# A change to a kernel

A Trainium2 kernel in raw Bass. Each change is traced through the code before it is run; then its result is given, and at the end why.

## The inputs

From the reference program:

~~~python
kernel_name = 'mk_adj_ffn_d1_adj_r2_7227b1'
~~~

The reference program's inputs, by name, type and shape:

~~~text
x: float32 [1354, 256]
adj: float32 [1354, 1354]
L0_gnn_Wq: float32 [256, 256]
L0_gnn_bq: float32 [256]
L0_gnn_Wk: float32 [256, 256]
L0_gnn_bk: float32 [256]
L0_gnn_Wv: float32 [256, 256]
L0_gnn_bv: float32 [256]
L0_ffn_router_w: float32 [256, 8]
L0_ffn_router_b: float32 [8]
L0_ffn_w1: float32 [8, 256, 512]
L0_ffn_b1: float32 [8, 512]
L0_ffn_wg: float32 [8, 512, 512]
L0_ffn_bg: float32 [8, 512]
L0_ffn_wv: float32 [8, 512, 512]
L0_ffn_bv: float32 [8, 512]
L0_ffn_w2: float32 [8, 512, 256]
L0_ffn_b2: float32 [8, 256]
~~~

## The kernel

This version passes the check below. Parts that the changes do not touch are left out, as marked.

~~~python
from contextlib import ExitStack
import concourse.bass as bass
from concourse import mybir
P = 128
ALU = mybir.AluOpType
ACT = mybir.ActivationFunctionType
AX_X = mybir.AxisListType.X
F32 = mybir.dt.float32
F32R = mybir.dt.float32r
BF16 = mybir.dt.bfloat16
I32 = mybir.dt.int32
U32 = mybir.dt.uint32
# ... lines 13 to 20 left out
    for sem, value in waits:
# ... lines 22 to 33 left out
):
    N, D = x.shape
    E, _, H = w1.shape
    TOPK = 2
    TILES = -(-N // P)
    LAST = N - (TILES - 1) * P
    KD, KH = D // P, H // P
    REGION = TILES * P + P
    BLOCKS = (TOPK * N + E - 1 + E * (P - 1)) // P
    MATS = 2 * E
    SLOTS = 3
# ... lines 45 to 47 left out
    CLEAR = -(-BLOCKS // CLEARS)
# ... lines 49 to 51 left out
    SLOT = 2 * (C_SIZE + W2_SIZE)
    B_SIZES = [H, H, D]
# ... lines 54 to 60 stand in the diff
    GROUPS = [(g, min(PER, TILES - g)) for g in range(0, TILES, PER)]
    FIRST = 2
    FACTORS = [(0, 2 * PER), (2 * PER, TILES - 2 * PER)]
    SCALE = float(D) ** -0.5
    def width(t):
        return LAST if t == TILES - 1 else P
    def span(t, n):
        return slice(t * P, t * P + n)
    with ExitStack() as ctx:
        def sem(name):
            return ctx.enter_context(nc.semaphore(name))
        def at(row, i):
            return row[:, i:i + 1]
        def tile_of(buf, i, n):
            return buf[:n, bass.ds(i, 1), :].rearrange("p a n -> p (a n)")
        base, top = -(-nc.sbuf_base // 32) * 32, nc.sbuf_usable_end
# ... lines 77 to 79 left out
            def place(self, name, shape, dt=F32):
                size = 2 if dt == BF16 else 4
                for s in shape[1:]:
                    size *= s
                t = nc.alloc_sbuf_tensor_at(name, shape, dt, offset=self.at)
                self.at += -(-size // 32) * 32
                assert self.at <= self.end, (name, self.at, self.end)
                return t
        keep = Area(base, top)
        x1 = keep.place("x1", [P, TILES, D])
        xn2_all_at = keep.at
        xn2_all = keep.place("xn2_all", [P, TILES, D])
# ... lines 92 to 107 left out
        region_base = keep.place("region_base", [P, E])
        scores_all = keep.place("scores_all", [P, TILES, E])
        top8 = keep.place("top8", [P, E])
        hot_all = keep.place("hot_all", [P, TILES, TOPK, E])
        pos_all = keep.place("pos_all", [P, TILES, TOPK])
        posi_all = keep.place("posi_all", [P, TILES, TOPK], I32)
# ... lines 114 to 119 left out
        hot_place = keep.place("hot_place", [P, TOPK, E])
        mv = keep.place("mv", [P, TILES, 2])
        rs = keep.place("rs", [P, 6, TILES])
# ... lines 123 to 126 left out
        gate_e = keep.place("gate_e", [P, TILES, E])
        gate_s = keep.place("gate_s", [P, 3, TILES])
        gates = keep.place("gates", [P, TOPK, TILES])
        negmax = keep.place("negmax", [P, 2])
        rowmax = keep.place("rowmax", [P, 1])
        rowsum = keep.place("rowsum", [P, 1])
# ... lines 133 to 145 stand in the diff
        bqk = keep.place("bqk", [P, 2, KD])
# ... lines 147 to 150 left out
        over = keep.place("over", [P, E, TILES])
# ... lines 152 to 158 stand in the diff
        def place_raw(i):
            at_i = keep.at
            raw[i] = keep.place(f"raw{i}", [P, KH, H])
            lo[i] = Area(at_i, keep.at).place(f"lo{i}", [P, KH, H], F32R)
# ... lines 163 to 168 left out
        moe_at = keep.at
# ... lines 170 to 185 left out
        passed = Area(first_row_at, keep.at).place("passed", [P, 2, 32, E])
# ... lines 187 to 208 left out
        after = Area(att_at, keep.at)
# ... lines 210 to 213 left out
        xblk = moe.place("xblk", [P, ROWS, D])
# ... lines 215 to 218 left out
        picked = moe.place("picked", [P, TILES, TOPK, D])
        ysum = moe.place("ysum", [P, YSUMS, D])
        ps = ctx.enter_context(nc.psum_tensor("ps", [P, 8, BANK], F32))
        flat = ps[:, :, :].rearrange("p b n -> p (b n)")
        COMB, MIX, MISC, SPARE = 5, 6, 7, 4
        BANK_G, BANK_U, BANK_GT, BANK_Y, BANK_B = (0, 1), (2, 3), (4, 6), 5, 7
        def bank_of(i):
            if i < 4:
                return (SPARE, COMB, 3, COMB)[i]
            return COMB if i < DRAIN else (COMB, 0, 1, 2)[(i - DRAIN) % 4]
# ... lines 229 to 235 stand in the diff
        ys = nc.dram_tensor("expert_out", [BLOCKS * P, D], F32, kind="Internal").ap()
# ... lines 237 to 240 left out
        cleared = sem("cleared")
        zeros_set, consts = sem("zeros_set"), sem("consts")
# ... lines 243 to 264 left out
        ln2_step, rough_done, newton2 = sem("ln2_step"), sem("rough_done"), sem("newton2")
# ... lines 266 to 273 stand in the diff
        rows_cleared = sem("rows_cleared")
        rows_in = [sem(f"rows_in{i}") for i in range(ROWS)]
        prod_in = [sem(f"prod_in{i}") for i in range(SLOTS)]
        w2_in = [sem(f"w2_in{i}") for i in range(SLOTS)]
        prod_hi, prod_lo, w2_hi, w2_lo = sem("prod_hi"), sem("prod_lo"), sem("w2_hi"), sem("w2_lo")
        bT_mm, bT_hi, bT_lo = sem("bT_mm"), sem("bT_hi"), sem("bT_lo")
        g_mm, g_sum, silu_done = sem("g_mm"), sem("g_sum"), sem("silu_done")
# ... lines 281 to 296 stand in the diff
            var, y, tmp = ln2[:n, 0:1], ln2[:n, 1:2], ln2[:n, 2:3]
            wait_ge(rough_done, t + 1)
            engine.tensor_scalar(var, var, -0.5, None, ALU.mult).then_inc(newton2, 1)
            for i in range(3):
                wait_ge(newton2, NEWTON2 * t + 2 * i + 1)
                engine.tensor_scalar(tmp, y, y, var, ALU.mult, ALU.mult).then_inc(newton2, 1)
                wait_ge(newton2, NEWTON2 * t + 2 * i + 2)
                engine.tensor_scalar(y, tmp, 1.5, y, ALU.add, ALU.mult).then_inc(newton2, 1)
        def factors_of(g):
            t0, n = FACTORS[g]
            return [mv[:, t0:t0 + n, 0], mv[:, t0:t0 + n, 1]] + [rs[:, i, t0:t0 + n] for i in range(4)]
        def finish_factors(wait_ge, engine, g, queue):
            mean, _, var, y, tmp, shift = factors_of(g)
            count = 14 * g
            def step(ins):
# ... lines 312 to 314 left out
                wait_ge(newton1, count)
# ... lines 316 to 328 left out
        def _(sp):
# ... lines 330 to 384 left out
            def load_weights(e):
# ... lines 386 to 389 left out
                else:
                    for r in range(2):
                        sp.wait_ge(prod_out[r], out_count(4 * e + 2 + r))
                    sp.dma_start(landed[:, e % SLOTS, AT_LO:AT_LO + C_SIZE], products[e, :, :]
                                 ).then_inc(prod_in[e % SLOTS], 16)
            def load_down(e):
                sp.dma_start(landed[:, e % SLOTS, AT_LO2:AT_LO2 + W2_SIZE].rearrange("p (k n) -> p k n", n=D),
                             w2[e].rearrange("(k p) n -> p k n", p=P)).then_inc(w2_in[e % SLOTS], 16)
            def load_bias(e):
# ... lines 399 to 403 left out
                sp.dma_start(bias[:, e % B_SLOTS, :], biases[e:e + 1, :].broadcast_to([P, B_SIZE])
                             ).then_inc(bias_in, 16)
# ... lines 406 to 412 stand in the diff
                j = s + 1
# ... lines 414 to 423 left out
                if s < CLEARS:
                    part = slice(s * CLEAR * P, min(BLOCKS, (s + 1) * CLEAR) * P)
                    sp.dma_start(ys[part, :].rearrange("(b p) d -> p b d", p=P),
                                 zeros[:, :].rearrange("p (a d) -> p a d", a=1)
                                 .broadcast_to([P, (part.stop - part.start) // P, D])).then_inc(ys_cleared, 16)
# ... lines 429 to 442 left out
            store_bias_row(TILES + 3)
# ... lines 444 to 453 stand in the diff
            load_bias(1)
# ... lines 455 to 458 left out
            sp.wait_ge(tables_done, 1)
            for e in range(SLOTS, E):
                done = sp.value_load(table8[0:1, e:e + 1], min_val=1, max_val=BLOCKS)
# ... lines 462 to 474 left out
            sp.wait_ge(y_out, 16 * BLOCKS)
        @block.gpsimd
        def _(pool):
            G = nc.gpsimd
            G.memset(ident[:, :], 0.0).then_inc(zeros_set, 1)
            G.memset(tri[:, :], 1.0).then_inc(zeros_set, 1)
            G.memset(ones[:, :], 1.0).then_inc(zeros_set, 1)
            G.memset(ones_f[:, :], 1.0).then_inc(consts, 1)
            G.memset(zeros[:, :], 0.0).then_inc(consts, 1)
            G.memset(first_row[:, :], 0.0).then_inc(consts, 1)
            pool.wait_ge(zeros_set, 3)
            G.affine_select(out=ident[:, :], in_=ident[:, :], compare_op=ALU.not_equal, fill=1.0,
                            base=0, pattern=[[-1, P]], channel_multiplier=1).then_inc(consts, 1)
            G.affine_select(out=tri[:, :], in_=tri[:, :], compare_op=ALU.is_gt, fill=0.0,
                            base=0, pattern=[[1, P]], channel_multiplier=-1).then_inc(consts, 1)
# ... lines 490 to 501 stand in the diff
            G.affine_select(out=tiles_to[:, :, :], in_=tiles_to[:, :, :], compare_op=ALU.is_ge, fill=0.0,
                            base=0, pattern=[[1, TILES], [-1, TILES]], channel_multiplier=0
                            ).then_inc(consts, 1)
            G.affine_select(out=up_to[:, :, :], in_=up_to[:, :, :], compare_op=ALU.is_ge, fill=0.0,
                            base=0, pattern=[[1, E], [-1, E]], channel_multiplier=0).then_inc(consts, 1)
            def add_bv(t):
# ... lines 508 to 512 left out
                G.tensor_tensor(x1[:w, t, :], x1[:w, t, :], bv_row[:w, :], ALU.add).then_inc(bv_added, 1)
            def chunk_lo(j, k):
                G.tensor_tensor(lo[j % RAWS][:, k, :], raw[j % RAWS][:, k, :], r32(hi[j % HIS][:, k, :]),
                                ALU.subtract).then_inc(m_lo, 1)
            def sum_lo(j):
                pool.wait_ge(acc_hi_done, j + 1)
                G.tensor_tensor(acc_lo[j % ACCS][:, :], acc[j % ACCS][:, :], r32(acc_hi[j % 2][:, :]),
                                ALU.subtract).then_inc(acc_lo_done, 1)
# ... lines 521 to 525 left out
            def count_tile(t):
                pool.wait_ge(rank_mm, t + 1)
                pool.wait_ge(counted_done, t + 1)
# ... lines 529 to 545 stand in the diff
            finish_factors(pool.wait_ge, G, 1, pool)
# ... lines 547 to 562 left out
            for s in range(1, TILES + 1):
                if 0 <= s - 2:
                    newton(pool.wait_ge, G, s - 2, P)
# ... lines 566 to 581 left out
            def product_lo(e):
# ... lines 583 to 591 left out
                G.tensor_tensor(weights[:, e % SLOTS, AT_LO:AT_LO + C_SIZE],
                                landed[:, e % SLOTS, AT_LO:AT_LO + C_SIZE],
                                r32(weights[:, e % SLOTS, AT_HI:AT_HI + C_SIZE]), ALU.subtract).then_inc(prod_lo, 1)
            def down_lo(e):
                if e >= SLOTS:
                    pool.wait_ge(w2_in[e % SLOTS], 16 * (e // SLOTS + 1))
                    G.tensor_copy(weights[:, e % SLOTS, AT_HI2:AT_HI2 + W2_SIZE],
                                  landed[:, e % SLOTS, AT_LO2:AT_LO2 + W2_SIZE]).then_inc(w2_hi, 1)
                pool.wait_ge(w2_hi, e + 1)
                G.tensor_tensor(weights[:, e % SLOTS, AT_LO2:AT_LO2 + W2_SIZE],
                                landed[:, e % SLOTS, AT_LO2:AT_LO2 + W2_SIZE],
                                r32(weights[:, e % SLOTS, AT_HI2:AT_HI2 + W2_SIZE]), ALU.subtract).then_inc(w2_lo, 1)
            product_lo(0)
            pool.wait_ge(tables_done, 1)
# ... lines 606 to 609 left out
            def add_first(t):
                n = width(t)
                pool.wait_ge(gathered[t][0], 16)
                G.tensor_scalar(picked[:n, t, 0, :], picked[:n, t, 0, :], gates[:n, 0, t:t + 1], None, ALU.mult
# ... lines 614 to 620 stand in the diff
                        add_first(t - 3)
# ... lines 622 to 624 left out
                    done = pool.value_load(needs[0:1, k, t:t + 1], min_val=1, max_val=BLOCKS)
                    pool.wait_ge(y_out, 16 * done)
                    pool.sem_inc(pool_passed)
                    pool.indirect_dma_start(
                        out=picked[:n, t, k, :], out_offset=None, in_=ys,
                        in_offset=bass.IndirectOffsetOnAxis(ap=ypos_i[:n, t, k:k + 1], axis=0)
                    ).then_inc(gathered[t][k], 16)
        @block.scalar
        def _(act):
# ... lines 634 to 818 left out
            keep_product(2 * LATE + 2)
# ... lines 820 to 828 stand in the diff
                if b >= 2:
                    act.wait_ge(u_mm, b - 1)
                copy(bT[b % 2][0][:, :, :], by_k(ps[:, BANK_B, 0:D], KD)).then_inc(bT_hi, 1)
            keep_product(2 * MATS - 2)
# ... lines 833 to 843 stand in the diff
                    act.wait_ge(g_sum, s + 1)
# ... lines 845 to 847 left out
                if 0 <= s - 1 < BLOCKS:
# ... lines 849 to 852 left out
                if 0 <= s - 3 < BLOCKS:
                    b = s - 3
                    act.wait_ge(y_sum, b + 1)
# ... lines 856 to 863 stand in the diff
                    down_hi(2)
            for s in range(BLOCKS + 3):
                experts(s)
        @block.tensor
        def _(pe):
            def product(o, pairs, begins=True, ends=True):
                m = [(a[i], b[j]) for a, b in pairs for i, j in PASSES]
                for n, (a, b) in enumerate(m):
                    last = nc.tensor.matmul(o, a, b, start=begins and n == 0, stop=ends and n == len(m) - 1)
                return last
            def both(pair, *index):
                return [buf[index] for buf in pair]
            pe.wait_ge(consts, 6)
            pe.wait_ge(wv_in, 16)
            for k in range(KD):
                for m in range(KD):
                    last = nc.tensor.transpose(ps[:, 5, k * D + m * P:k * D + (m + 1) * P],
                                               wv_raw[:, m, k * P:(k + 1) * P], ident[:, :])
            last.then_inc(wvT_mm, 1)
# ... lines 883 to 888 left out
            for m in range(KD):
                for k in range(KD):
                    last = nc.tensor.matmul(ps[:, 4 + 2 * m, 0:VW], wq_raw[:, k, m * P:(m + 1) * P],
                                            wk_raw[:, k, :], start=k == 0, stop=k == KD - 1)
            last.then_inc(wqk_mm, 1)
            TURNED = 64
            def turn_biases():
# ... lines 896 to 899 left out
                for m in range(KD):
                    for k in range(KD):
                        last = nc.tensor.matmul(ps[:, 7, TURNED + m:TURNED + m + 1], wk_raw[:, k, m * P:(m + 1) * P],
                                                bqk[:, 0, k:k + 1], start=k == 0, stop=k == KD - 1)
                last.then_inc(small_mm, 1)
            def transpose_x(t):
# ... lines 906 to 911 left out
                for k in range(KD):
                    last = nc.tensor.transpose(ps[:, t % 2, k * P:k * P + w],
                                               xn2_all[:w, t, k * P:(k + 1) * P], ident[:w, :w])
                last.then_inc(xnT_done, 1)
            def turn_w1(e, r, bank):
                if r == 0:
                    pe.wait_ge(w1_in, 16 * (e + 1))
                for k in range(2):
                    for d in range(KD):
                        last = nc.tensor.transpose(ps[:, bank, k * D + d * P:k * D + (d + 1) * P],
# ... lines 922 to 928 left out
            def multiply(j, d, chunks=range(KH)):
# ... lines 930 to 932 left out
                last = product(ps[:, bank_of(2 * j + d), :],
# ... lines 934 to 1062 left out
            def turn_xn2(t):
# ... lines 1064 to 1067 left out
                for k in range(KD):
                    last = nc.tensor.transpose(ps[:, MISC, k * P:k * P + n], xn2_all[:n, t, k * P:(k + 1) * P],
# ... lines 1070 to 1128 left out
            def turn_rows(b):
# ... lines 1130 to 1134 left out
                for k in range(KD):
                    last = nc.tensor.transpose(ps[:, BANK_B, k * P:(k + 1) * P], xblk[:, b % ROWS, k * P:(k + 1) * P],
# ... lines 1137 to 1152 left out
            def part(e, c, n):
                return weights[:, bass.ds(e % SLOTS, 1), c:c + n].rearrange("p a n -> p (a n)")
            def against(o, stationary, e, ats, width, K):
                m = [(k, i, j) for k in range(K) for i, j in PASSES]
                for n, (k, i, j) in enumerate(m):
# ... lines 1158 to 1167 stand in the diff
                    if s >= 2:
                        pe.wait_ge(silu_done, s - 1)
# ... lines 1170 to 1175 stand in the diff
                    if s >= 2:
# ... lines 1177 to 1179 left out
                    against(ps[:, BANK_U[s % 2], :], bT[s % 2], e_gu, (AT_HI + KD * H, AT_LO + KD * H), H, KD
                            ).then_inc(u_mm, 1)
                if 0 <= s - 1 < BLOCKS:
                    b = s - 1
                    pe.wait_ge(gated_done, b + 1)
# ... lines 1185 to 1191 stand in the diff
                                                   gated[:, b % 2, k * P:(k + 1) * P], ident[:, :])
                    last.then_inc(gT_mm, 1)
                if 0 <= s - 2 < BLOCKS:
                    b = s - 2
                    pe.wait_ge(w2_lo, e_y + 1)
# ... lines 1197 to 1199 left out
                    against(ps[:, BANK_Y, 0:D], gT[b % 2], e_y, (AT_HI2, AT_LO2), D, KH).then_inc(y_mm, 1)
            for s in range(BLOCKS + 2):
                experts(s)
        @block.vector
        def _(dve):
            V = nc.vector
            def sub(o, a, b):
                return V.tensor_tensor(o, a, b, ALU.subtract)
            MAGIC = float(0x5f3759df)
            def rough_rsqrt(y, var):
                return V.tensor_scalar(y.bitcast(I32), var.bitcast(I32), -0.5, MAGIC, ALU.mult, ALU.add)
            V.memset(mv[:, :, :], 1.0).then_inc(mv_done, 1)
# ... lines 1212 to 1218 stand in the diff
                dve.wait_ge(x_in[g], 16 if t0 + n < TILES else 32)
# ... lines 1220 to 1226 left out
            def rough_factors(g):
                _, var, half, y, _, _ = factors_of(g)
                V.tensor_scalar(half, var, EPS, None, ALU.add).then_inc(rough1, 1)
                dve.wait_ge(rough1, 2 * g + 1)
                rough_rsqrt(y, half).then_inc(rough1, 1)
            def v_rows(t):
                w = width(t)
                dve.wait_ge(v_hi, t + 1)
                V.tensor_scalar(row_add[:w, t:t + 1], ps[:w, 2 + t % 2, D:D + 1], bqk_sum[:w, :], SCALE,
                                ALU.add, ALU.mult).then_inc(row_done, 1)
                sub(v[:w, t, 1, :], ps[:w, 2 + t % 2, 0:D], r32(v[:w, t, 0, :])).then_inc(v_lo, 1)
# ... lines 1238 to 1337 left out
            def choose(t):
# ... lines 1339 to 1357 left out
                wait(dve, counted_done, t)
                V.tensor_tensor(chosen[:n, t % 2, :], hot_all[:n, t, 0, :], hot_all[:n, t, 1, :], ALU.add
                                ).then_inc(chosen_done, 1)
            def place_first(t):
                n = width(t)
                bank = SPARE if t >= TILES - 3 else MISC
                dve.wait_ge(rank_mm, t + 1)
                if t == TILES - 1:
                    dve.wait_ge(total_mm, 1)
                V.tensor_tensor(place_in[:n, :], ps[:n, bank, 288:288 + E], region_base[:n, :], ALU.add
                                ).then_inc(rank_sum, 1)
            def place_rest(t):
                n = width(t)
# ... lines 1371 to 1380 stand in the diff
                place_rest(t)
            def add_mix(t):
# ... lines 1383 to 1386 left out
                V.scalar_tensor_tensor(x1[:n, t, :], ps[:n, MIX, 0:D], rowinv[:n, :], x1[:n, t, :],
                                       ALU.mult, ALU.add).then_inc(mix_sum, 1)
# ... lines 1389 to 1394 left out
                V.tensor_scalar(ln2[:n, 0:1], mv2[:n, 1:2], EPS, None, ALU.add).then_inc(ln2_step, 1)
# ... lines 1396 to 1441 left out
            def last_rest():
# ... lines 1443 to 1449 stand in the diff
            first_rest(2)
            w1_rest(1, 0, SPARE)
# ... lines 1452 to 1474 left out
            sub(acc_lo[(MATS - 1) % ACCS][:, :], acc[(MATS - 1) % ACCS][:, :], r32(acc_hi[(MATS - 1) % 2][:, :])
                ).then_inc(acc_lo_done, 1)
            steps = [0]
# ... lines 1478 to 1561 stand in the diff
                dve.wait_ge(part_added, 2 * t + 2)
                V.scalar_tensor_tensor(x1[:n, t, :], picked[:n, t, 1, :], gates[:n, 1, t:t + 1],
# ... lines 1564 to 1571 stand in the diff
                    V.tensor_tensor(ps[:, BANK_G[s % 2], :], ps[:, BANK_G[s % 2], :], bias_part(e_gu, 0), ALU.add
                                    ).then_inc(g_sum, 1)
                if s + 1 < BLOCKS:
# ... lines 1575 to 1580 stand in the diff
                                    ).then_inc(u_sum, 1)
                    dve.wait_ge(u_sum, s + 1)
                    dve.wait_ge(silu_done, s + 1)
                    if s >= 2:
# ... lines 1585 to 1595 stand in the diff
                    if b >= YSUMS:
                        dve.wait_ge(y_out, 16 * (b - YSUMS + 1))
                    V.tensor_tensor(ysum[:, b % YSUMS, :], ps[:, BANK_Y, 0:D], bias_part(e_y, 2), ALU.add
# ... lines 1599 to 1605 stand in the diff
        "L0_ffn_router_w", "L0_ffn_router_b", "L0_ffn_w1", "L0_ffn_b1", "L0_ffn_wg", "L0_ffn_bg",
        "L0_ffn_wv", "L0_ffn_bv", "L0_ffn_w2", "L0_ffn_b2"]
def kernel(**inputs):
# ... lines 1609 to 1613 left out
    for name in _INS:
        a = np.ascontiguousarray(inputs[name])
        arrays[f"in_{name}"] = a
        args.append(nc.dram_tensor(f"in_{name}", a.shape, mybir.dt.from_np(a.dtype), kind="ExternalInput").ap())
# ... lines 1618 to 1621 left out
~~~

## The check

Each version is built for the chip and then run in the instruction-level simulator with its race detector on. The run must end, and the outputs must be finite and agree with the reference within bounds. A version can fail by a data race, a semaphore race, a deadlock, NaN or inf, wrong values, a read of memory that it has not written, or a refusal by the build. The simulator fills memory that was never written with NaN and refuses most reads of bytes that still belong to an earlier tile.

## Change 1, to the kernel above

~~~diff
--- before.py
+++ after.py
@@ -54,7 +54,7 @@
     B_AT = [sum(B_SIZES[:i]) for i in range(3)]
     B_SIZE = sum(B_SIZES)
     B_SLOTS = 3
-    ROWS, YSUMS = 4, 3
+    ROWS, YSUMS = 6, 3
     VW = D + 2
     CHUNKS = [(c, min(BANK, N - c)) for c in range(0, N, BANK)]
     PER = BANK // P
@@ -133,13 +133,13 @@
         rowinv = keep.place("rowinv", [P, 1])
         count = keep.place("count", [P, 8, E])
         block_row = keep.place("block_row", [P, 32], I32)
-        step_experts = keep.place("step_experts", [P, BLOCKS + 4, 2], I32)
+        block_expert = keep.place("block_expert", [P, BLOCKS], I32)
+        until = keep.place("until", [P, TOPK, TILES, TILES])
         thresholds = keep.place("thresholds", [P, E, TILES])
         block_no = keep.place("block_no", [P, 32])
         up_to = keep.place("up_to", [P, E, E])
         tiles_to = keep.place("tiles_to", [P, TILES, TILES])
         late_hot = keep.place("late_hot", [P, TILES, TOPK], BF16)
-        rows_kept = keep.place("rows_kept", [P, TILES * TOPK])
         needs = keep.place("needs", [P, TOPK, TILES], I32)
         table8 = keep.place("table8", [P, E], I32)
         ypos_i = keep.place("ypos_i", [P, TILES, TOPK], I32)
@@ -152,7 +152,6 @@
         spread = keep.place("spread", [P, E, E])
         block_f = keep.place("block_f", [P, 3, 32])
         hot_delta = keep.place("hot_delta", [P, TILES * TOPK, E])
-        gate_h = keep.place("gate_h", [P, TILES, E])
         stats = keep.place("stats", [P, TILES, 6])
         comb_at = keep.at
         raw, hi, w1T, lo = [None] * RAWS, [None] * HIS, [None] * 2, [None] * RAWS
@@ -229,7 +228,7 @@
         def out_count(i):
             n = i // 2 + 1
             return 32 * n if n <= 2 else 64 + 16 * (n - 2)
-        xs = nc.dram_tensor("expert_rows", [E * REGION, D], F32, kind="Internal").ap()
+        xs = nc.dram_tensor("expert_rows", [P + E * REGION, D], F32, kind="Internal").ap()
         biases = nc.dram_tensor("biases", [E, B_SIZE], F32, kind="Internal").ap()
         products = nc.dram_tensor("products", [E, P, C_SIZE], F32, kind="Internal").ap()
         first_products = nc.dram_tensor("first_products", [P, 2 * C_SIZE], F32, kind="Internal").ap()
@@ -266,8 +265,8 @@
         xn2_done = sem("xn2_done")
         xn2T_mm, xn2T_done, router_mm = sem("xn2T_mm"), sem("xn2T_done"), sem("router_mm")
         rscore, routed, chosen_done = sem("rscore"), sem("routed"), sem("chosen_done")
-        rank_mm, rank_sum, rank_hot, pos_done, posi_done, counted_done = (
-            sem("rank_mm"), sem("rank_sum"), sem("rank_hot"), sem("pos_done"), sem("posi_done"),
+        rank_mm, rank_sum, placed_step, posi_done, counted_done = (
+            sem("rank_mm"), sem("rank_sum"), sem("placed_step"), sem("posi_done"),
             sem("counted_done"))
         scattered, total_mm, tab = sem("scattered"), sem("total_mm"), sem("tab")
         rows_done, experts_set, tables_done = sem("rows_done"), sem("experts_set"), sem("tables_done")
@@ -281,16 +280,12 @@
         u_mm, u_sum, gated_done = sem("u_mm"), sem("u_sum"), sem("gated_done")
         gT_mm, gT_hi, gT_lo = sem("gT_mm"), sem("gT_hi"), sem("gT_lo")
         y_mm, y_sum, y_out = sem("y_mm"), sem("y_sum"), sem("y_out")
-        gate_in, gate_exp = sem("gate_in"), sem("gate_exp")
+        gate_step = sem("gate_step")
         gathered = [[sem(f"gathered{t}_{k}") for k in range(TOPK)] for t in range(TILES)]
         part_added, added, result_out = sem("part_added"), sem("added"), sem("result_out")
         pool_passed, ys_cleared = sem("pool_passed"), sem("ys_cleared")
-        gathers_set = sem("gathers_set")
         def r32(ap):
             return ap.bitcast(F32)
-        def experts_of(engine, s):
-            return nc.values_load_multi_w_load_instructions(
-                step_experts[0:1, s + 2, :], engines=[engine], min_val=0, max_val=E - 1)[1]
         NEWTON2 = 7
         ROUTED = 7
         def newton(wait_ge, engine, t, n):
@@ -406,7 +401,7 @@
             def clear_rows(t):
                 if t > 0:
                     sp.wait_ge(rows_cleared, 16 * t)
-                sp.dma_start(xs.rearrange("(e c p) d -> p c e d", e=E, p=P)[:, t, :, :],
+                sp.dma_start(xs[P:, :].rearrange("(e c p) d -> p c e d", e=E, p=P)[:, t, :, :],
                              zeros[:, :].rearrange("p (a d) -> p a d", a=1).broadcast_to([P, E, D])
                              ).then_inc(rows_cleared, 16)
             for s in range(TILES + 1):
@@ -444,10 +439,10 @@
             store_product(2 * TILES + 6)
             store_product(2 * TILES + 7)
             sp.wait_ge(scattered, 16 * TOPK * TILES)
-            sp.dma_start(xblk[:, 0, :], xs[0:P, :]).then_inc(rows_in[0], 16)
+            sp.dma_start(xblk[:, 0, :], xs[P:2 * P, :]).then_inc(rows_in[0], 16)
             sp.wait_ge(rows_done, 1)
-            for i in range(1, 3):
-                row = sp.value_load(at(block_row[0:1, :], i), min_val=0, max_val=E * REGION - P)
+            for i in range(1, ROWS):
+                row = sp.value_load(at(block_row[0:1, :], i), min_val=P, max_val=E * REGION)
                 sp.dma_start(xblk[:, i, :], xs[bass.ds(row, P), :]).then_inc(rows_in[i], 16)
             load_weights(2)
             load_down(2)
@@ -490,12 +485,17 @@
             G.tensor_copy(ones_r[:, :], ones[:, :]).then_inc(consts, 1)
             G.iota(iota8[:, :], pattern=[[1, E]], base=0, channel_multiplier=0,
                    allow_small_or_imprecise_dtypes=True).then_inc(consts, 1)
-            G.iota(region_base[:, :], pattern=[[REGION, E]], base=0, channel_multiplier=0,
+            G.iota(region_base[:, :], pattern=[[REGION, E]], base=P, channel_multiplier=0,
                    allow_small_or_imprecise_dtypes=True).then_inc(consts, 1)
+            G.iota(posi_all[:, TILES - 1, :], pattern=[[REGION, TOPK]], base=P + TILES * P, channel_multiplier=1
+                   ).then_inc(consts, 1)
+            G.memset(xn2_all[:, TILES - 1, :], 0.0).then_inc(consts, 1)
             G.iota(thresholds[:, :, :], pattern=[[0, E], [P, TILES]], base=0, channel_multiplier=0,
                    allow_small_or_imprecise_dtypes=True).then_inc(consts, 1)
-            G.iota(block_no[:, :], pattern=[[1, 32]], base=0, channel_multiplier=0,
+            G.iota(block_no[:, :], pattern=[[1, 32]], base=1, channel_multiplier=0,
                    allow_small_or_imprecise_dtypes=True).then_inc(consts, 1)
+            pool.wait_ge(consts, 12)
+            G.memset(thresholds[:, :, 0:1], -1.0).then_inc(consts, 1)
             G.memset(up_to[:, :, :], 1.0).then_inc(zeros_set, 1)
             G.memset(tiles_to[:, :, :], 1.0).then_inc(zeros_set, 1)
             pool.wait_ge(zeros_set, 5)
@@ -529,17 +529,17 @@
                 G.tensor_tensor(counted[:width(t), :], counted[:width(t), :], chosen[:width(t), t % 2, :], ALU.add
                                 ).then_inc(counted_done, 1)
             def scatter(t):
-                n = width(t)
                 pool.wait_ge(rows_cleared, 16 * (t + 1))
                 pool.wait_ge(posi_done, t + 1)
                 for k in range(TOPK):
                     pool.indirect_dma_start(
-                        out=xs, out_offset=bass.IndirectOffsetOnAxis(ap=posi_all[:n, t, k:k + 1], axis=0),
-                        in_=xn2_all[:n, t, :], in_offset=None).then_inc(scattered, 16)
+                        out=xs, out_offset=bass.IndirectOffsetOnAxis(ap=posi_all[:, t, k:k + 1], axis=0),
+                        in_=xn2_all[:, t, :], in_offset=None).then_inc(scattered, 16)
             def x_rows(t):
                 w = width(t)
                 G.tensor_scalar(xn2_all[:w, t, :], x1[:w, t, :], rs[:w, 1, t:t + 1], rs[:w, 3, t:t + 1],
                                 ALU.mult, ALU.add).then_inc(xn_last_done, 1)
+            pool.wait_ge(consts, 15)
             pool.wait_ge(factors_done, 1)
             for t in range(FIRST, 2 * PER):
                 x_rows(t)
@@ -614,7 +614,6 @@
                                 ).then_inc(part_added, 1)
                 pool.wait_ge(part_added, 2 * t + 1)
                 G.tensor_tensor(x1[:n, t, :], x1[:n, t, :], picked[:n, t, 0, :], ALU.add).then_inc(part_added, 1)
-            pool.wait_ge(gathers_set, 1)
             for k in range(TOPK):
                 for t in range(TILES):
                     if k == 0 and t >= 3:
@@ -820,9 +819,8 @@
             down_hi(1)
             keep_product(2 * LATE + 3)
             def load_rows(b):
-                if b >= ROWS:
-                    act.wait_ge(bT_mm, b - ROWS + 1)
-                row = act.value_load(at(block_row[0:1, :], b), min_val=0, max_val=E * REGION - P)
+                act.wait_ge(bT_mm, b - ROWS + 1)
+                row = act.value_load(at(block_row[0:1, :], b), min_val=P, max_val=E * REGION)
                 act.dma_start(xblk[:, b % ROWS, :], xs[bass.ds(row, P), :]).then_inc(rows_in[b % ROWS], 16)
             def rows_hi(b):
                 act.wait_ge(bT_mm, b + 1)
@@ -833,11 +831,14 @@
             keep_bias_row(LATE + 2, MIX)
             rows_hi(0)
             keep_product(2 * MATS - 1)
-            act.wait_ge(gate_in, 1)
-            nc.scalar.activation(gate_e[:, :, :], gate_e[:, :, :], ACT.Exp).then_inc(gate_exp, 1)
+            act.wait_ge(gate_step, 1)
+            nc.scalar.activation(gate_e[:, :, :], gate_e[:, :, :], ACT.Exp).then_inc(gate_step, 1)
             act.wait_ge(ys_cleared, 16 * CLEARS)
+            act.wait_ge(rows_done, 1)
             act.wait_ge(scattered, 16 * TOPK * TILES)
             def experts(s):
+                if s + ROWS < BLOCKS:
+                    load_rows(s + ROWS)
                 if s + 1 < BLOCKS:
                     rows_hi(s + 1)
                 if 0 <= s < BLOCKS:
@@ -856,8 +857,6 @@
                     if b > 0:
                         act.wait_ge(y_out, 16 * b)
                     act.dma_start(ys[span(b, P), :], ysum[:, b % YSUMS, :]).then_inc(y_out, 16)
-                if s + 3 < BLOCKS:
-                    load_rows(s + 3)
                 if s == 1:
                     slot_hi(2)
                 if s == 2:
@@ -1158,10 +1157,14 @@
                     last = nc.tensor.matmul(o, stationary[i][:, k, :], part(e, ats[j] + k * width, width),
                                             start=n == 0, stop=n == len(m) - 1)
                 return last
+            expert = {0: 0}
+            def load_expert(s):
+                if s == 1:
+                    pe.wait_ge(experts_set, 1)
+                if 0 < s < BLOCKS:
+                    expert[s] = pe.value_load(at(block_expert[0:1, :], s), min_val=0, max_val=E - 1)
             def experts(s):
-                if s == 1:
-                    pe.wait_ge(experts_set, 2)
-                e_y, e_gu = experts_of(mybir.EngineType.PE, s) if s > 0 else (0, 0)
+                e_y, e_gu = expert.get(s - 2), expert.get(s)
                 if 0 <= s < BLOCKS:
                     pe.wait_ge(prod_lo, e_gu + 1)
                     pe.wait_ge(bT_lo, s + 1)
@@ -1170,6 +1173,7 @@
                     else:
                         pe.wait_ge(prod_done, 2 * MATS - 2 + 2 * s)
                     against(ps[:, BANK_G[s % 2], :], bT[s % 2], e_gu, (AT_HI, AT_LO), H, KD).then_inc(g_mm, 1)
+                    load_expert(s + 1)
                 if 0 <= s and s + 1 < BLOCKS:
                     turn_rows(s + 1)
                 if 0 <= s < BLOCKS:
@@ -1185,7 +1189,7 @@
                     if b >= 2:
                         pe.wait_ge(gT_lo, b - 1)
                     else:
-                        pe.wait_ge(experts_set, 2)
+                        pe.wait_ge(rows_done, 1)
                         pe.wait_ge(bias_row_done, MATS)
                     for k in range(KH):
                         last = nc.tensor.transpose(ps[:, BANK_GT[b % 2], k * P:(k + 1) * P],
@@ -1212,7 +1216,7 @@
             V.memset(counted[:, :], 0.0).then_inc(counted_done, 1)
             for buf in (scores_all, hot_all, pos_all):
                 V.memset(buf[:, TILES - 1], 0.0).then_inc(cleared, 1)
-            V.memset(step_experts[:, :, :], 0).then_inc(cleared, 1)
+            V.memset(block_expert[:, :], 0).then_inc(cleared, 1)
             V.memset(wk_raw[:, :, D + 1], 0.0).then_inc(cleared, 1)
             def statistics(g):
                 t0, n = GROUPS[g]
@@ -1371,10 +1375,10 @@
                 dve.wait_ge(rank_sum, t + 1)
                 V.tensor_tensor(hot_place[:n, :, :], hot_all[:n, t, :, :],
                                 place_in[:n, :].rearrange("p (a e) -> p a e", a=1)
-                                .broadcast_to([n, TOPK, E]), ALU.mult).then_inc(rank_hot, 1)
-                dve.wait_ge(rank_hot, t + 1)
-                V.tensor_reduce(pos_all[:n, t, :], hot_place[:n, :, :], AX_X, ALU.add).then_inc(pos_done, 1)
-                dve.wait_ge(pos_done, t + 1)
+                                .broadcast_to([n, TOPK, E]), ALU.mult).then_inc(placed_step, 1)
+                dve.wait_ge(placed_step, 2 * t + 1)
+                V.tensor_reduce(pos_all[:n, t, :], hot_place[:n, :, :], AX_X, ALU.add).then_inc(placed_step, 1)
+                dve.wait_ge(placed_step, 2 * t + 2)
                 V.tensor_copy(posi_all[:n, t, :], pos_all[:n, t, :]).then_inc(posi_done, 1)
             def place_tile(t):
                 place_first(t)
@@ -1443,7 +1447,7 @@
                 for k in range(KH):
                     sub(lo[(MATS - 1) % RAWS][:, k, :], raw[(MATS - 1) % RAWS][:, k, :],
                         r32(hi[(MATS - 1) % HIS][:, k, :])).then_inc(m_lo, 1)
-            dve.wait_ge(consts, 12)
+            dve.wait_ge(consts, 15)
             dve.wait_ge(row_done, TILES)
             gather_bias(2)
             logits(0)
@@ -1478,84 +1482,94 @@
             def table(ins):
                 steps[0] += 1
                 ins.then_inc(tab, 1)
-                dve.wait_ge(tab, steps[0])
+                return steps[0]
+            def after(step):
+                dve.wait_ge(tab, step)
             nblk, upto, weight, ends, shift = (count[:, i, :] for i in range(5))
-            last = count[:, 5, 0:1]
             tokens = ps[:, SPARE, 320:320 + E]
-            b, e_of, row = (block_f[:, i, 0:BLOCKS] for i in range(3))
+            rows_of = ps[:, SPARE, 352:352 + TILES * TOPK].rearrange("p (t k a) -> p k a t", k=TOPK, a=1)
+            b, row = (block_f[:, i, 0:BLOCKS] for i in (0, 2))
             p0, p1 = passed[:, 0, 0:BLOCKS, :], passed[:, 1, 0:BLOCKS, :]
+            beyond = passed[:, 0, :, :].rearrange("p b e -> p (b e)")[:, 0:TOPK * TILES * TILES].rearrange(
+                "p (n u) -> p n u", u=TILES)
+            row_count, block_count = rs[:, 2:4, :], rs[:, 4:6, :]
+            at_row = rs[:, 0:2, :].rearrange("p a t -> p (a t)")
             def over_blocks(c):
                 return c.rearrange("p (a e) -> p a e", a=1).broadcast_to([P, BLOCKS, E])
             def over_experts(c):
                 return c.rearrange("p (t a) -> p t a", a=1).broadcast_to([P, TILES, E])
-            table(V.tensor_tensor(over[:, :, :], tokens.rearrange("p (e a) -> p e a", a=1).broadcast_to([P, E, TILES]),
-                                  thresholds[:, :, :], ALU.is_gt))
-            table(V.tensor_reduce(nblk, over[:, :, :], AX_X, ALU.add))
-            table(V.tensor_scalar(nblk, nblk, 1.0, None, ALU.max))
-            table(V.tensor_tensor(spread[:, :, :], up_to[:, :, :],
-                                  nblk.rearrange("p (a e) -> p a e", a=1).broadcast_to([P, E, E]), ALU.mult))
-            table(V.tensor_reduce(upto, spread[:, :, :], AX_X, ALU.add))
-            table(V.tensor_scalar(weight, nblk, -float(P), float(REGION), ALU.mult, ALU.add))
-            table(V.tensor_scalar(last, upto[:, E - 1:E], -1.0, None, ALU.add))
-            table(V.tensor_scalar(b, block_no[:, 0:BLOCKS], last, None, ALU.min))
-            table(V.tensor_tensor(p0, over_blocks(upto), b.rearrange("p (b a) -> p b a", a=1)
-                                  .broadcast_to([P, BLOCKS, E]), ALU.is_le))
-            table(V.tensor_tensor(p1, p0, over_blocks(weight), ALU.mult))
-            table(V.tensor_reduce(row, p1, AX_X, ALU.add))
+            n_over = table(V.tensor_tensor(over[:, :, :], tokens.rearrange("p (e a) -> p e a", a=1)
+                                           .broadcast_to([P, E, TILES]), thresholds[:, :, :], ALU.is_gt))
+            n_most = table(V.tensor_reduce(gate_s[:, 0, :], scores_all[:, :, :], AX_X, ALU.max))
+            after(n_over)
+            n_nblk = table(V.tensor_reduce(nblk, over[:, :, :], AX_X, ALU.add))
+            after(n_most)
+            sub(gate_e[:, :, :], scores_all[:, :, :], over_experts(gate_s[:, 0, :])).then_inc(gate_step, 1)
+            after(n_nblk)
+            n_spread = table(V.tensor_tensor(spread[:, :, :], up_to[:, :, :],
+                                             nblk.rearrange("p (a e) -> p a e", a=1).broadcast_to([P, E, E]),
+                                             ALU.mult))
+            n_weight = table(V.tensor_scalar(weight, nblk, -float(P), float(REGION), ALU.mult, ALU.add))
+            after(n_spread)
+            n_upto = table(V.tensor_reduce(upto, spread[:, :, :], AX_X, ALU.add))
+            n_until = table(V.tensor_tensor(until[:, :, :, :],
+                                            tiles_to[:, :, :].rearrange("p (a t) u -> p a t u", a=1)
+                                            .broadcast_to([P, TOPK, TILES, TILES]),
+                                            rows_of.broadcast_to([P, TOPK, TILES, TILES]), ALU.mult))
+            after(n_upto)
+            n_b = table(V.tensor_scalar(b, block_no[:, 0:BLOCKS], upto[:, E - 1:E], None, ALU.min))
+            n_ends = table(sub(ends, upto, nblk))
+            after(n_b)
+            n_p0 = table(V.tensor_tensor(p0, over_blocks(upto), b.rearrange("p (b a) -> p b a", a=1)
+                                         .broadcast_to([P, BLOCKS, E]), ALU.is_lt))
+            after(n_ends)
+            n_shift = table(V.scalar_tensor_tensor(shift, ends, float(P), region_base[:, :], ALU.mult, ALU.subtract))
+            after(n_p0)
+            n_p1 = table(V.tensor_tensor(p1, p0, over_blocks(weight), ALU.mult))
+            V.tensor_reduce(block_expert[:, :], p0, AX_X, ALU.add).then_inc(experts_set, 1)
+            after(n_p1)
+            n_row = table(V.tensor_reduce(row, p1, AX_X, ALU.add))
+            n_delta = table(V.tensor_tensor(hot_delta[:, :, :], hot_all[:, :, :, :].rearrange("p t k e -> p (t k) e"),
+                                            shift.rearrange("p (a e) -> p a e", a=1)
+                                            .broadcast_to([P, TILES * TOPK, E]), ALU.mult))
+            after(n_row)
             V.scalar_tensor_tensor(block_row[:, 0:BLOCKS], b, float(P), row, ALU.mult, ALU.add).then_inc(rows_done, 1)
-            table(V.tensor_copy(rows_kept[:, :], ps[:, SPARE, 352:352 + TILES * TOPK]))
-            table(V.tensor_reduce(e_of, p0, AX_X, ALU.add))
-            for i in range(2):
-                V.tensor_copy(step_experts[:, 4 - 2 * i:4 - 2 * i + BLOCKS, i], e_of).then_inc(experts_set, 1)
-            dve.wait_ge(experts_set, 2)
-            table(V.tensor_reduce(gate_s[:, 0, :], scores_all[:, :, :], AX_X, ALU.max))
-            sub(gate_e[:, :, :], scores_all[:, :, :], over_experts(gate_s[:, 0, :])).then_inc(gate_in, 1)
+            after(n_delta)
+            n_at = table(V.tensor_reduce(at_row, hot_delta[:, :, :], AX_X, ALU.add))
+            n_counts = table(V.tensor_reduce(row_count, until[:, :, :, :], AX_X, ALU.add))
+            after(n_at)
+            table(V.tensor_tensor(ypos_i[:, :, :].rearrange("p t k -> p (t k)"), at_row,
+                                  pos_all[:, :, :].rearrange("p t k -> p (t k)"), ALU.add))
+            table(V.tensor_copy(table8[:, SLOTS:E], upto[:, 0:E - SLOTS]))
             dve.wait_ge(bT_hi, 1)
             sub(bT[0][1][:, :, :], ps[:, BANK_B, 0:D].rearrange("p (k n) -> p k n", n=P), r32(bT[0][0][:, :, :])
                 ).then_inc(bT_lo, 1)
-            table(V.tensor_copy(table8[:, SLOTS:E], upto[:, 0:E - SLOTS]))
-            table(sub(ends, upto, nblk))
-            table(V.scalar_tensor_tensor(shift, ends, float(P), region_base[:, :], ALU.mult, ALU.subtract))
-            table(V.tensor_tensor(hot_delta[:, :, :], hot_all[:, :, :, :].rearrange("p t k e -> p (t k) e"),
-                                  shift.rearrange("p (a e) -> p a e", a=1).broadcast_to([P, TILES * TOPK, E]),
-                                  ALU.mult))
-            at_row = rs[:, 0:2, :].rearrange("p a t -> p (a t)")
-            table(V.tensor_reduce(at_row, hot_delta[:, :, :], AX_X, ALU.add))
-            table(V.tensor_tensor(ypos_i[:, :, :].rearrange("p t k -> p (t k)"), at_row,
-                                  pos_all[:, :, :].rearrange("p t k -> p (t k)"), ALU.add))
-            dve.sem_inc(tables_done)
-            rows_of = rows_kept[:, :].rearrange("p (t k) -> p k t", k=TOPK)
-            both_passed = passed[:, :, :, :].rearrange("p a b e -> p (a b e)")
-            until = both_passed[:, 0:TOPK * TILES * TILES].rearrange("p (k t u) -> p k t u", k=TOPK, t=TILES)
-            beyond = both_passed[:, 256:256 + TOPK * TILES * TILES].rearrange("p (n u) -> p n u", u=TILES)
-            row_count, block_count = rs[:, 2:4, :], rs[:, 4:6, :]
-            def late_tables(s):
-                if s == 1:
-                    for k in range(TOPK):
-                        table(V.tensor_tensor(until[:, k, :, :], tiles_to[:, :, :],
-                                              rows_of[:, k:k + 1, :].broadcast_to([P, TILES, TILES]), ALU.mult))
-                    table(V.tensor_reduce(row_count, until[:, :, :, :], AX_X, ALU.add))
-                if s == 2:
-                    table(V.tensor_tensor(beyond[:, :, :],
-                                          row_count.rearrange("p k (t a) -> p (k t) a", a=1)
-                                          .broadcast_to([P, TOPK * TILES, TILES]),
-                                          thresholds[:, 0:1, :].broadcast_to([P, TOPK * TILES, TILES]), ALU.is_gt))
-                    table(V.tensor_reduce(block_count.rearrange("p k t -> p (k t)"), beyond[:, :, :], AX_X, ALU.add))
-                if s == 3:
-                    for k in range(TOPK):
-                        table(V.tensor_scalar(needs[:, k, :], block_count[:, k, :], upto[:, E - 3 + k:E - 2 + k], None,
-                                              ALU.add))
-                    dve.wait_ge(gate_exp, 1)
-                    table(V.tensor_reduce(gate_s[:, 1, :], gate_e[:, :, :], AX_X, ALU.add))
-                if s == 4:
-                    table(V.reciprocal(gate_s[:, 2, :], gate_s[:, 1, :]))
-                    table(V.tensor_tensor(gate_e[:, :, :], gate_e[:, :, :], over_experts(gate_s[:, 2, :]), ALU.mult))
-                if s in (5, 6):
-                    k = s - 5
-                    table(V.tensor_tensor(gate_h[:, :, :], gate_e[:, :, :], hot_all[:, :, k, :], ALU.mult))
-                    table(V.tensor_reduce(gates[:, k, :], gate_h[:, :, :], AX_X, ALU.add))
-                if s == 6:
-                    dve.sem_inc(gathers_set)
+            dve.wait_ge(experts_set, 1)
+            n_beyond = table(V.tensor_tensor(beyond[:, :, :],
+                                             row_count.rearrange("p k (t a) -> p (k t) a", a=1)
+                                             .broadcast_to([P, TOPK * TILES, TILES]),
+                                             thresholds[:, 0:1, :].broadcast_to([P, TOPK * TILES, TILES]), ALU.is_gt))
+            after(n_beyond)
+            n_blocks = table(V.tensor_reduce(block_count.rearrange("p k t -> p (k t)"), beyond[:, :, :], AX_X, ALU.add))
+            after(n_blocks)
+            table(V.tensor_tensor(needs[:, :, :], block_count,
+                                  upto[:, E - 3:E - 1].rearrange("p (k a) -> p k a", a=1)
+                                  .broadcast_to([P, TOPK, TILES]), ALU.add))
+            def gate_weights():
+                dve.wait_ge(gate_step, 2)
+                chosen_e = hot_delta[:, :, :].rearrange("p (t k) e -> p t k e", k=TOPK)
+                n_sum = table(V.tensor_reduce(gate_s[:, 1, :], gate_e[:, :, :], AX_X, ALU.add))
+                n_chosen = table(V.tensor_tensor(chosen_e, gate_e[:, :, :].rearrange("p t (a e) -> p t a e", a=1)
+                                                 .broadcast_to([P, TILES, TOPK, E]), hot_all[:, :, :, :], ALU.mult))
+                after(n_sum)
+                n_inv = table(V.reciprocal(gate_s[:, 2, :], gate_s[:, 1, :]))
+                after(n_chosen)
+                n_raw = table(V.tensor_reduce(at_row, hot_delta[:, :, :], AX_X, ALU.add))
+                after(n_raw)
+                last = table(V.tensor_tensor(gates[:, :, :], at_row.rearrange("p (t k) -> p k t", k=TOPK),
+                                             gate_s[:, 2:3, :].broadcast_to([P, TOPK, TILES]), ALU.mult))
+                after(last)
+                dve.sem_inc(tables_done)
             def add_second(t):
                 n = width(t)
                 dve.wait_ge(gathered[t][1], 16)
@@ -1564,8 +1578,12 @@
                                        x1[:n, t, :], ALU.mult, ALU.add).then_inc(added, 1)
             def bias_part(e, p):
                 return tile_of(bias[:, :, B_AT[p]:B_AT[p] + B_SIZES[p]], e % B_SLOTS, P)
+            expert = {0: 0}
+            def load_expert(s):
+                if s < BLOCKS:
+                    expert[s] = dve.value_load(at(block_expert[0:1, :], s), min_val=0, max_val=E - 1)
             def experts(s):
-                e_y, e_gu = experts_of(mybir.EngineType.DVE, s) if s > 0 else (0, 0)
+                e_y, e_gu = expert.get(s - 2), expert.get(s)
                 if 0 <= s < BLOCKS:
                     dve.wait_ge(bias_in, 16 * e_gu + 16)
                     dve.wait_ge(g_mm, s + 1)
@@ -1575,6 +1593,8 @@
                     dve.wait_ge(bT_hi, s + 2)
                     sub(bT[(s + 1) % 2][1][:, :, :], ps[:, BANK_B, 0:D].rearrange("p (k n) -> p k n", n=P),
                         r32(bT[(s + 1) % 2][0][:, :, :])).then_inc(bT_lo, 1)
+                if s == 0:
+                    gate_weights()
                 if 0 <= s < BLOCKS:
                     dve.wait_ge(u_mm, s + 1)
                     V.tensor_tensor(ps[:, BANK_U[s % 2], :], ps[:, BANK_U[s % 2], :], bias_part(e_gu, 1), ALU.add
@@ -1585,11 +1605,14 @@
                         dve.wait_ge(gT_mm, s - 1)
                     V.tensor_tensor(gated[:, s % 2, :], ps[:, BANK_U[s % 2], :], silu[:, :], ALU.mult
                                     ).then_inc(gated_done, 1)
+                    if s == 0:
+                        load_expert(1)
                 if 0 <= s - 1 < BLOCKS:
                     b = s - 1
                     dve.wait_ge(gT_hi, b + 1)
                     sub(gT[b % 2][1][:, :, :], ps[:, BANK_GT[b % 2], :].rearrange("p (k n) -> p k n", n=P),
                         r32(gT[b % 2][0][:, :, :])).then_inc(gT_lo, 1)
+                    load_expert(s + 1)
                 if 0 <= s - 2 < BLOCKS:
                     b = s - 2
                     dve.wait_ge(y_mm, b + 1)
@@ -1599,7 +1622,6 @@
                                     ).then_inc(y_sum, 1)
             for s in range(BLOCKS + 2):
                 experts(s)
-                late_tables(s)
             for t in range(TILES):
                 add_second(t)
 _INS = ["x", "adj", "L0_gnn_Wq", "L0_gnn_bq", "L0_gnn_Wk", "L0_gnn_bk", "L0_gnn_Wv", "L0_gnn_bv",
~~~

### Trace

1. The hunks, in order.
   - `ROWS` 4→6 widens `xblk` and `rows_in`.
   - `keep` drops `step_experts`, `rows_kept`, `gate_h`; gains `block_expert`, `until`.
   - `xs` gains P leading rows, and `clear_rows` uses `xs[P:]`.
   - `placed_step` replaces `rank_hot` and `pos_done`; `gate_step` replaces `gate_in` and `gate_exp`; `gathers_set` and `experts_of` go.
   - SP loads rows 0..5, offset by P.
   - Pool `consts`: `region_base` base P, `posi_all` last-tile iota, `xn2_all` last-tile memset, `block_no` base 1, `thresholds` column 0 set to -1.
   - `scatter` uses all 128 partitions.
   - ACT `load_rows(s + ROWS)` moves to the head of a step and gains a `rows_done` wait.
   - PE loads `block_expert` per step; its bank 4 guard becomes `rows_done`.
   - DVE: placement waits, `consts` 15, tables rewritten with `after(step)`, `gate_weights` at s=0, `load_expert`.

2. `consts` count. `ones_f`, `zeros`, `first_row` give 3; `ident`, `tri` 5; `ones_r` 6; `iota8` 7; `region_base` 8; `posi_all` 9; `xn2_all` 10; `thresholds` 11; `block_no` 12. Then `pool.wait_ge(consts, 12)` orders the -1 memset (13); `tiles_to` 14; `up_to` 15. The PE's wait for 6 still covers `ident`, `tri`, `ones_r`. DVE and Pool wait for 15. The counts agree.

3. Does the index algebra survive the shift? With 1-based b' = b+1, `is_lt` on `upto < b+1` equals the old `upto <= b`. The clamp `min(b', upto[E-1])` equals the old clamp plus one. The row is P(b+1) + Σ(REGION − P·nblk), which is P + e·REGION + P·local, matching `region_base`. The maximum stays within E·REGION, the bound given. `shift` subtracts the new `region_base` and `pos_all` contains it, so `ypos_i` is unchanged. A threshold of -1 makes `nblk` at least 1, replacing the `max`. `needs` becomes at least `upto[E-3+k] + 1`, which stays within BLOCKS since each expert has at least one block. The values hold.

4. Last-tile scatter. Rows from LAST up go to `P + TILES*P + k*REGION + p`, the spare chunk of regions 0 and 1. These indices are unique within each DMA and in bounds. DVE overwrites `posi_all[:n]` after its `consts` 15 wait. Could the clear of chunk TILES overlap? `scatter(TILES-1)` waits only for `16*TILES`. The calls of `clear_rows` are in left-out lines, so whether that chunk is ever cleared is not visible. The tenant at `xn2_all_at` is left out too.

5. Row slots. SP fills slots 0..5. ACT at s=0 loads block 6 into slot 0 after `bT_mm` 1, the transpose that read slot 0; at s=5, block 11 into slot 5 after `bT_mm` 6. Each wait matches its reader. The earlier fill of slots 3..5 touches moe memory whose previous tenants are left out; the size of that area cannot be formed.

6. PE bank 4. `n_over` and `n_until` read PSUM `SPARE` = 4, and `BANK_GT[0]` is 4. Transposes for b=0 wait `rows_done`. That increment is issued after `after(n_delta)`, and `n_delta` is a later `tab` number than `n_until`, so both bank 4 readers are complete. The removed `rows_kept` copy is not missed.

7. DVE operand forms. `until[P,2,T,T]` and `chosen_e[P,T,2,E]` have three free dims per operand. The Trainium skill (DVE scalar operands page) names the tensor-tensor layout as three 3-D patterns, with the channel count carried apart per the SBUF page, so they fit. `n_until` has one PSUM input, which is allowed. The reduce into int32 `block_expert` sums at most seven ones and is numerically exact; whether the builder objects to an int32 sum is not stated.

8. Table dependencies, one at a time; `tab` numbers run: over 1, most 2, nblk 3, spread 4, weight 5, upto 6, until 7, b 8, ends 9, p0 10, shift 11, p1 12, row 13, delta 14, at 15, counts 16, ypos 17, table8 18, beyond 19, blocks 20, needs 21.
   - nblk waits 1; the gate subtraction waits 2; spread and weight wait 3; upto waits 4; b and ends wait 6; p0 waits 8.
   - shift waits 9; p1 and the expert reduce wait 10; row waits 12; delta (reads shift, 11) waits 13 first.
   - `block_row` waits 13 and 14; at (reads delta) is covered by 14, and counts (reads until, 7) too.
   - ypos waits 15.
   - needs waits 20.

9. Which wait covers beyond, number 19? It reads `row_count`, that is `rs[:, 2:4, :]`, written by `n_counts = table(V.tensor_reduce(row_count, until...))`, number 16. The last table wait before it is `after(n_at)`, value 15. Two other waits follow. `dve.wait_ge(bT_hi, 1)` is met by ACT's `rows_hi(0)`, which printed lines tie to row loading and transposing, not to `tab` 16. `dve.wait_ge(experts_set, 1)` is met by the `block_expert` reduce, issued before number 13. Neither implies 16, and `n_counts` is never passed to `after`.

10. Does queue order close it? The Trainium skill (VectorE page) says the DRAIN does not make a same-engine read-after-write safe and that such a read needs a semaphore. It also reports that one intervening DVE op removed the stale reads when measured; ypos, the `table8` copy and the `bT` subtraction stand between. That is timing on silicon, not an ordering edge; a race detector that follows semaphores has no edge from 16 to 19. For `n_beyond`, `experts_set` protects only the alias of `beyond` onto `p0`. The suspicion stays open: a write of `rs[:, 2:4]` and a read of it with nothing ordering them.

11. The rest of DVE. `gate_weights` waits `gate_step` 2 (DVE 1, then ACT after waiting for 1). Overwriting `hot_delta` follows `after(n_blocks)` = 20, past its reader 15. Overwriting `at_row` follows `after(n_chosen)`, past ypos 17. `after(last)` covers every table before `tables_done`, so Pool's `needs`, `ypos_i` and `gates` are complete and `gathers_set` is not missed.

12. Deadlock? DVE at s=0 needs `bT_hi` 2, which needs PE `turn_rows(1)` after the gate matmul, which needs `prod_lo` 1. Pool issues `product_lo(0)` before waiting `tables_done`. PE's `load_expert(1)` needs `experts_set`, set before DVE's loop. ACT does the exponential before its new waits. No cycle appears in the printed lines.

13. Weighing. The one fault the printed lines establish is the unordered `row_count` read by `n_beyond`, present on every schedule because the edge is absent. The hidden clear of chunk TILES and the moe tenants could add another data race. The int32 reduce is a small build risk. The forecast is a data race reported on `rs` at `n_beyond`.

Verdict before the run: it fails with a data race (chance of passing: 24 in 100).

### Result

The version was refused by the build.

~~~text
ValueError: Not accumulating in float32! This might be a precision bug. Fix or silence `with nc.allow_low_precision(reason=...):`
  line 1642, in kernel: attention_then_top2_experts(nc, *args)
  line 1207, in attention_then_top2_experts: @block.vector
  line 1529, in _: V.tensor_reduce(block_expert[:, :], p0, AX_X, ALU.add).then_inc(experts_set, 1)
~~~

## Trying a fix

The build refuses, at line 1529, an add reduction whose output is not float32: `V.tensor_reduce(block_expert[:, :], p0, AX_X, ALU.add)`, where `block_expert` is placed as `I32`. Step 7 found the small sum exact but left this objection open. The change set it off: it dropped the old `e_of` reduction and its copies. The repair is to sum in float32 and convert afterwards. Row 1 of `block_f` is float32 and unused; a `tensor_copy` after `n_row` converts it and raises `experts_set`. The other printed add reductions write float32 tiles. The refusal also came before the race of step 9 could show, so `after(n_counts)` is put in front of `n_beyond`.

~~~diff
--- before.py
+++ after.py
@@ -1489,5 +1489,5 @@
             tokens = ps[:, SPARE, 320:320 + E]
             rows_of = ps[:, SPARE, 352:352 + TILES * TOPK].rearrange("p (t k a) -> p k a t", k=TOPK, a=1)
-            b, row = (block_f[:, i, 0:BLOCKS] for i in (0, 2))
+            b, e_of, row = (block_f[:, i, 0:BLOCKS] for i in range(3))
             p0, p1 = passed[:, 0, 0:BLOCKS, :], passed[:, 1, 0:BLOCKS, :]
             beyond = passed[:, 0, :, :].rearrange("p b e -> p (b e)")[:, 0:TOPK * TILES * TILES].rearrange(
@@ -1527,5 +1527,5 @@
             after(n_p0)
             n_p1 = table(V.tensor_tensor(p1, p0, over_blocks(weight), ALU.mult))
-            V.tensor_reduce(block_expert[:, :], p0, AX_X, ALU.add).then_inc(experts_set, 1)
+            table(V.tensor_reduce(e_of, p0, AX_X, ALU.add))
             after(n_p1)
             n_row = table(V.tensor_reduce(row, p1, AX_X, ALU.add))
@@ -1534,4 +1534,5 @@
                                             .broadcast_to([P, TILES * TOPK, E]), ALU.mult))
             after(n_row)
+            V.tensor_copy(block_expert[:, :], e_of).then_inc(experts_set, 1)
             V.scalar_tensor_tensor(block_row[:, 0:BLOCKS], b, float(P), row, ALU.mult, ALU.add).then_inc(rows_done, 1)
             after(n_delta)
@@ -1546,4 +1547,5 @@
                 ).then_inc(bT_lo, 1)
             dve.wait_ge(experts_set, 1)
+            after(n_counts)
             n_beyond = table(V.tensor_tensor(beyond[:, :, :],
                                              row_count.rearrange("p k (t a) -> p (k t) a", a=1)
~~~

The sum becomes `tab` 13 and `n_row` 14, so `after(n_row)` covers the copy's input. `experts_set` still implies that `p0` has been read before `beyond` overwrites it, and `n_counts`, now 17, is awaited before its reader. Later numbers shift together through `steps[0]`, and no space is added. The risk left is in hidden lines: earlier tenants of slots 3 to 5, the last-tile rows and their clear. A pass is somewhat likelier than not. Chance of passing: 66 in 100.

The patched version passed the check.

The pass confirms that a float32 sum followed by a conversion satisfies the build. It cures the fault for the check and gives up the direct reduction into `block_expert`. `after(n_counts)` closes the gap of step 9, but no run tested it alone, so the race it is meant for stays unshown. The pass also bears out the hidden tenants and clear for this check; the patched version was not run on a chip.

## Why change 1 failed

The message refuses an add-reduction that does not accumulate in float32, unless it is silenced with `nc.allow_low_precision`. The patched version, which reduces the same `p0` into the float32 `e_of`, was built, so the output's dtype decides and not the size of the values: an exact sum of zeros and ones is refused too. Before the change, `e_of`, a slice of the float32 `block_f`, took the sum, and `V.tensor_copy(step_experts[...], e_of)` made the integers. A copy converts and accumulates nothing.

On a chip. The build refuses this version, so no program exists and nothing reaches a chip.

The trace in hindsight. Step 7 reached the deciding line, judged the sum "numerically exact" and left the builder's view open; step 13 then ranked it "a small build risk". The printed code pointed to it: the other add-reductions write float32 tiles, and the removed lines reduced into `e_of` before copying to int32.

Steps 6 and 8 misplace two waits, without harm to their conclusions. `n_delta` is issued before `after(n_row)`, so it follows the wait for 12 and not 13, which still covers `shift` at 11. The `block_row` operation follows `after(n_row)` and precedes `after(n_delta)`, so `rows_done` rests on 13 and not 14, which still covers the bank 4 readers at 1 and 7.

The counts of step 9 hold: `n_counts` is 16, `n_beyond` is 19, and the last earlier `tab` wait is for 15. The missing edge on `row_count` is there in the printed code, but the forecast race was never run: the failing version was not built, and the patched version has `after(n_counts)` in front of the reader. A refusal by the build is met before any race that the simulator could report.

To carry over. When a change makes an add-reduction write a tile that is not float32, check the output's dtype against the builder's accumulation check, however small the sums. Settle a possible build refusal before weighing a race, because the build comes first.
